# A change to a kernel

A Trainium2 kernel in raw Bass. Each change is traced through the code before it is run; then its result is given, and at the end why.

## The inputs

From the reference program:

~~~python
kernel_name = 'mk_gps_d2_gnn_r8_627e7e'
~~~

The reference program's inputs, by name, type and shape:

~~~text
x: float32 [1250, 512]
src: int32 [40000]
dst: int32 [40000]
edge_attr_64: float32 [40000, 64]
L0_gnn_W_l: float32 [512, 512]
L0_gnn_b_l: float32 [512]
L0_gnn_W_r: float32 [512, 512]
L0_gnn_gamma: float32 [512]
L0_gnn_beta: float32 [512]
L0_mix_W_qk: float32 [1024, 512]
L0_ffn_attn_norm_w: float32 [512]
L0_ffn_wq: float32 [512, 512]
L0_ffn_wk: float32 [512, 512]
L0_ffn_wv: float32 [512, 512]
L0_ffn_wo: float32 [512, 512]
L0_ffn_ffn_norm_w: float32 [512]
L0_ffn_router_w: float32 [512, 8]
L0_ffn_w1: float32 [8, 512, 2048]
L0_ffn_w2: float32 [8, 2048, 512]
L1_gnn_u: float32 [1, 16]
L1_gnn_W1: float32 [576, 1024]
L1_gnn_b1: float32 [1024]
L1_gnn_W2: float32 [1024, 512]
L1_gnn_b2: float32 [512]
L1_mix_w_qkv: float32 [512, 1536]
L1_mix_proj_mat: float32 [8, 64, 64]
L1_mix_w_proj: float32 [512, 512]
L1_mix_b_proj: float32 [512]
L1_ffn_router_w: float32 [512, 8]
L1_ffn_w1: float32 [8, 512, 256]
L1_ffn_b1: float32 [8, 256]
L1_ffn_w2: float32 [8, 256, 512]
L1_ffn_b2: float32 [8, 512]
~~~

## The kernel

This version passes the check below. Parts that the changes do not touch are left out, as marked.

~~~python
from contextlib import ExitStack
import concourse.bass as bass
from concourse import mybir
F32 = mybir.dt.float32
FR = mybir.dt.float32r
BF = mybir.dt.bfloat16
F16 = mybir.dt.float16
I32 = mybir.dt.int32
U32 = mybir.dt.uint32
ALU = mybir.AluOpType
ACT = mybir.ActivationFunctionType
AX = mybir.AxisListType
N = 1250
D = 512
P = 125
NT = 10
NE = 40000
NST = 40
KT = 8
CH = [(0, 418), (418, 416), (834, 416)]
GROUPS = ((0, 384), (384, 128), (512, 384), (896, 384))
EXP_ROWS = 1280
CAP = 512
SLAB = 1024
NSTG = 3
NSPL = 3
BIG = float(2 ** 33)
C5 = [(0, 500), (500, 500), (1000, 250)]
class Queue:
    def __init__(self, sem):
        self.sem, self.chain = sem, False
        self.n = 0
        self.items = []
        self.stack = []
        self.seen = {}
        self.pending = []
        self.regs = {}
    def op(self, fn, after=(), inc=True, sem=None, dma=None):
        waits = list(after) + self.pending
        self.pending = []
        if self.chain and self.n:
            waits.append((self.sem, self.n))
        need = {}
        for s, v in waits:
# ... lines 45 to 59 left out
        return (self.sem, self.n)
    def last(self):
        if self.items and self.items[-1][0] == "op" and self.items[-1][3] is None:
            k, w, f, _, _ = self.items[-1]
            self.items[-1] = (k, w, f, self.sem, 1)
            self.n += 1
        return (self.sem, self.n)
    def load(self, names, flags):
        self.flush()
        self.items.append(("load", list(zip(names, flags))))
    def begin_if(self, flag, idle=None):
        self.flush()
        self.stack.append(((self.items, self.n, dict(self.seen), flag, idle), []))
        self.items = []
# ... lines 74 to 80 left out
        skip = [(d.sem, d.n - k, k) for d, k in skipped.items()]
# ... lines 82 to 86 left out
    def flush(self):
        if self.pending:
            todo = [(s, v) for s, v in self.pending if self.seen.get(s, 0) < v]
            for s, v in todo:
                self.seen[s] = max(v, self.seen.get(s, 0))
            self.pending = []
            self.items.append(("wait", todo))
    def emit(self, e, items=None):
        for it in self.items if items is None else items:
# ... lines 96 to 120 left out
    def __init__(self, sem):
        self.sem, self.n = sem, 0
class Ring:
    def __init__(self, bufs):
        self.bufs, self.i = bufs, 0
        self.free = [[] for _ in bufs]
        self.held = [False for _ in bufs]
    def get(self):
        assert not all(self.held)
        while self.held[self.i % len(self.bufs)]:
            self.i += 1
        j = self.i % len(self.bufs)
        self.i += 1
        self.held[j] = True
        return j, self.bufs[j], self.free[j]
    def put(self, j, toks):
        self.free[j] = list(toks)
        self.held[j] = False
def build(nc, a, out):
    ctx = ExitStack()
    def sem(name):
        return ctx.enter_context(nc.semaphore(name))
    pe = Queue(sem("s_pe"))
# ... lines 144 to 149 left out
    def stream(name):
        s = Stream(sem(name))
        streams.append(s)
        return s
    def alloc(st, name, shape, dt):
        return st.enter_context(nc.sbuf_tensor(name, shape, dt))
    def mm(o, l, r, start, stop, after=(), inc=False, skip=False):
        return pe.op(lambda e: nc.tensor.matmul(o, l, r, start=start, stop=stop, skip_group_check=skip),
                     after, inc)
    def mm3(o, A, B, first, last, after=(), inc=False, skip=False):
        mm(o, A[0], B[0], first, False, after, skip=skip)
        mm(o, A[0], B[1], False, False, skip=skip)
        return mm(o, A[1], B[0], False, last, inc=inc, skip=skip)
    def mm2(o, A, b, first, last, after=(), inc=False, skip=False):
        mm(o, A[0], b, first, False, after, skip=skip)
        return mm(o, A[1], b, False, last, inc=inc, skip=skip)
    def transp(o, i, idn, after=(), inc=False):
        return pe.op(lambda e: nc.tensor.transpose(o, i, idn), after, inc)
    def tt(o, x, y, op, after=(), q=None):
        return (q or dve).op(lambda e: e.tensor_tensor(o, x, y, op), after)
    def ts(o, x, s1, s2, op0, op1=None, after=(), q=None):
        if op1 is None:
            return (q or dve).op(lambda e: e.tensor_scalar(o, x, s1, None, op0), after)
        return (q or dve).op(lambda e: e.tensor_scalar(o, x, s1, s2, op0, op1), after)
    def stt(o, x, s, y, op0, op1, after=()):
        return dve.op(lambda e: e.scalar_tensor_tensor(o, x, s, y, op0, op1), after)
    def copy(o, x, after=(), q=None):
        return (q or dve).op(lambda e: e.tensor_copy(o, x), after)
    def acopy(o, x, after=()):
        return act.op(lambda e: e.copy(o, x), after)
    def actv(o, x, func, after=(), bias=0.0, scale=1.0, accum=None):
        if accum is None:
            return act.op(lambda e: e.activation(o, x, func, bias=bias, scale=scale), after)
        return act.op(lambda e: e.activation(o, x, func, bias=bias, scale=scale, accum_out=accum), after)
    def memset(o, v, q=None, after=()):
        return (q or pool).op(lambda e: e.memset(o, v), after)
    def recip(o, x, after=()):
        return dve.op(lambda e: e.reciprocal(o, x), after)
    def reduce(o, x, op, after=(), negate=False):
        return dve.op(lambda e: e.tensor_reduce(o, x, AX.X, op, negate=negate), after)
    def dma(o, i, st, after=(), q=None):
        return (q or sp).op(lambda e: e.dma_start(o, i), after, dma=st)
    def rows125(o, i, st, after=()):
        dma(o[0:120], i[0:120], st, after)
        return dma(o[120:125], i[120:125], st, after)
    def split(hi, lo, src, after=(), q=None):
        t = acopy(hi, src, after)
        return tt(lo, src, hi.bitcast(F32), ALU.subtract, [t, *after], q=q)
    def barrier():
        toks = [q.last() for q in engines if q.n or q.items]
        toks = [t for t in toks if t[1]] + [(s.sem, s.n) for s in streams if s.n]
        for q in engines:
            q.pending = list(toks)
    def chained(on):
        for q in (act, dve, pool):
            if q.chain and not on and q.n:
                q.pending = q.pending + [(q.sem, q.n)]
            q.chain = on
    XR = alloc(ctx, "XR", [128, NT, D], F32)
    WST = alloc(ctx, "WST", [128, NSTG, SLAB], F32)
    WH = alloc(ctx, "WH", [128, NSPL, SLAB], FR)
    WL = alloc(ctx, "WL", [128, NSPL, SLAB], FR)
    ident = alloc(ctx, "ident", [128, 128], F32)
# ... lines 213 to 221 left out
    Xs = nc.dram_tensor("Xs", (8 * EXP_ROWS, D), F32, kind="Internal").ap()
    Ys = nc.dram_tensor("Ys", (8 * EXP_ROWS, D), F32, kind="Internal").ap()
    AG = nc.dram_tensor("AG", (N, 64), F32, kind="Internal").ap()
    X1 = nc.dram_tensor("X1", (N, D), F32, kind="Internal").ap()
    PS = ctx.enter_context(nc.psum_tensor("PS", [128, 8, 512], F32))
    banks = [PS[:, i, :] for i in range(8)]
    s_in = stream("d_in")
    s_z = [Stream(sem(f"d_z{i}")) for i in range(2)]
    class Slab:
        def __init__(self, i, tok):
            self.i, self.k, self.tok = i, i % NSPL, [tok]
        def part(self, off, kt, n):
            return [(WH[:, self.k, off + t * n:off + (t + 1) * n], WL[:, self.k, off + t * n:off + (t + 1) * n])
                    for t in range(kt)]
    class Slabs:
        def __init__(self, pieces):
            self.pieces = pieces
            self.loaded = self.cut = self.used = 0
            self.dtok, self.ctok = {}, {}
            self.stage_free = [[] for _ in range(NSTG)]
            self.free = [[] for _ in range(NSPL)]
            self.busy = [False] * NSPL
# ... lines 244 to 259 left out
        def split(self):
            i = self.cut
            while self.loaded <= i:
                self.load()
            j, k = i % NSTG, i % NSPL
            assert not self.busy[k]
            self.busy[k] = True
            t = split(WH[:, k, :], WL[:, k, :], WST[:, j, :], [self.dtok[i], *self.free[k]])
            self.stage_free[j] = [t]
            self.ctok[i] = t
            self.cut += 1
            while self.loaded < i + NSTG and self.loaded < len(self.pieces):
                self.load()
        def ahead(self):
            while self.cut < min(self.used + 1, len(self.pieces)) and not self.busy[self.cut % NSPL]:
                self.split()
        def next(self):
            i = self.used
            while self.cut <= i:
                self.split()
            self.used += 1
            self.ahead()
            return Slab(i, self.ctok[i])
        def done(self, s, toks):
            self.free[s.k] = list(toks)
            self.busy[s.k] = False
            self.ahead()
    w_st = [Stream(sem(f"d_w{j}")) for j in range(NSTG)]
    def rowtiles(w):
        return w.rearrange("(k p) n -> p k n", p=128)
    def expert_slabs(w1, w2, e, F):
        s = [[(0, rowtiles(w1[e][:, 256 * c:256 * (c + 1)]))] for c in range(F // 256)]
        return s + [[(0, rowtiles(w2[e][256 * c:256 * (c + 1), :]))] for c in range(F // 256)]
# ... lines 293 to 320 left out
    for _ in range(NSTG):
        main_a.load()
    def tile_stats(i, after):
        return dve.op(lambda e: e.bn_stats(st6[0:P, i, :], XR[0:P, i, :]), after)
    def norm_stats(t):
        for i in range(NT):
            t = dve.op(lambda e, i=i: e.bn_aggr(mv[0:P, i, :], st6[0:P, i, :]), [t])
        t = actv(rstd[0:P, :], mv[0:P, :, 1], ACT.Sqrt, [t, t_zf], bias=eps[0:P, :])
        return recip(rstd[0:P, :], rstd[0:P, :], [t])
    def normed(o, i, after=()):
        return ts(o, XR[0:P, i, :], mv[0:P, i, 0:1], rstd[0:P, i:i + 1], ALU.subtract, ALU.mult, after)
    def to_fm(src, ring, after):
        j, b, w = ring.get()
        for c in range(4):
            t = transp(b[:, 128 * c:128 * c + P], src[:, 128 * c:128 * (c + 1)], ident[0:P, 0:P],
                       [*after, *w], inc=c == 3)
        return j, b.rearrange("p (c n) -> p c n", c=4)[:, :, 0:P], t
    def elu1(ps, n, hi, lo, tmp, after, parts=128):
        j, t3, w = tmp.get()
        x, y = t3[0:parts, 0, 0:n], t3[0:parts, 1, 0:n]
        t = ts(x, ps, 0.0, None, ALU.min, None, [*after, *w])
        t = actv(x, x, ACT.Exp, [t])
        t_ps = stt(y, ps, 0.0, x, ALU.max, ALU.add, [t])
        t = split(hi, lo, y, [t_ps, *after])
        tmp.put(j, [t])
        return t_ps, t
    def query(c5, Wq, X, wt, Q, free, tmp, ring):
        h = c5 % 2
        o = 2 * P * c5
        for m in range(4):
            j, bk, w = ring.get()
            for k in range(4):
                t = mm3(bk[:, 0:2 * P], Wq[m][k], (X[0][:, k, o:o + 2 * P], X[1][:, k, o:o + 2 * P]),
                        k == 0, k == 3, [*w, *wt], inc=k == 3)
            t_ps, t_q = elu1(bk[:, 0:2 * P], 2 * P, Q[0][h][:, m, :], Q[1][h][:, m, :], tmp, [t, *free[h]])
            ring.put(j, [t_ps])
        return t_q
    def mcols(sA, sB):
        r = []
        for s in (sA, sB):
            W = s.part(0, 4, 256)
            for m in range(2):
                r.append([(x[:, 128 * m:128 * (m + 1)], y[:, 128 * m:128 * (m + 1)]) for x, y in W])
        return r
    ph = ExitStack()
# ... lines 366 to 380 left out
    t_e = rows125(v3(ints[1]), e3(a["dst"]), s_e)
    t_b = memset(onesB[:], 1.0)
    f_free = [[], []]
    def find(b, t):
        f = flt[b % 2]
        t1 = ts(f[0:P, 0, :], dstf[0:P, :], float(P * b), None, ALU.is_ge, None, [t, *f_free[b % 2]])
        t2 = stt(f[0:P, 1, :], dstf[0:P, :], float(P * (b + 1)), f[0:P, 0, :], ALU.is_lt, ALU.mult, [t1])
        t = reduce(fl[0:P, b, :], v3(f[:, 1, :]), ALU.max, [t2])
        f_free[b % 2] = [t]
        return t
# ... lines 391 to 395 left out
    ring = Ring(banks)
# ... lines 397 to 422 left out
    ZR = alloc(mx, "ZR", [128, 128], FR)
# ... lines 424 to 428 left out
    ring = Ring(banks[5:8])
# ... lines 430 to 433 left out
    def kv_step(i, t_k):
        k2 = i % 2
        for c in range(4):
            cs = slice(128 * c, 128 * (c + 1))
            A = (kth[k2][0:P, cs], ktl[k2][0:P, cs])
            mm3(PS[:, c, :], A, (xnh[0:P, i, :], xnl[0:P, i, :]), i == 0, i == NT - 1, [t_k])
            t = mm2(PS[:, 4, 2 * c:2 * c + 2], A, onesR[0:P, :], False, i == NT - 1, inc=c == 3, skip=True)
        kt_free[k2] = [t]
        return t
# ... lines 443 to 446 left out
        j, bk, w = ring.get()
# ... lines 448 to 468 left out
    ring = ring2
    j, bk, w = ring.get()
# ... lines 471 to 479 left out
    for c5 in range(5):
# ... lines 481 to 483 left out
        for h in range(2):
# ... lines 485 to 487 left out
            for c in range(4):
                A = (qth[c5 % 2][:, c, P * h:P * (h + 1)], qtl[c5 % 2][:, c, P * h:P * (h + 1)])
                t = mm3(bk2[0:P, 0:2], A, (ksh[:, c, :], ksl[:, c, :]), c == 0, c == 3, [*w, *w2, t_now, t_kv],
                        inc=c == 3)
            for c in range(4):
                A = (qth[c5 % 2][:, c, P * h:P * (h + 1)], qtl[c5 % 2][:, c, P * h:P * (h + 1)])
# ... lines 494 to 504 left out
    ring = Ring(banks)
    for half in range(2):
# ... lines 507 to 524 left out
    ZB = alloc(ed, "ZB", [128, 512], BF)
    ZF = alloc(ed, "ZF", [128, D], F32)
# ... lines 527 to 563 left out
    AC = [(0, 512), (512, 512), (1024, 226)]
    def part(b, c):
        return PS[0:P, 3 * (b % 2) + c, :]
    def idle(q, b, x):
        if q is pe:
            return lambda e: nc.tensor.matmul(part(b, 0)[:, 0:2], ZB[0:P, 0:P], ZB[0:P, 0:2], start=False, stop=False,
                                              skip_group_check=True)
        if q is act:
            return lambda e: e.copy(scr[act][0:1, 45 * b + x:45 * b + x + 1], ZB[0:1, 0:1])
        if q in scr:
            return lambda e: e.memset(scr[q][0:1, 45 * b + x:45 * b + x + 1], 0.0)
        return None
    def soft_split(hi, lo, src, after, w):
        j, f, wf = pf.get()
        shape = src.shape
        n = shape[1] if len(shape) == 2 else shape[1] * shape[2]
        f = f[0:shape[0], 0:n]
        if len(shape) == 3:
            f = f.rearrange("p (c n) -> p c n", c=shape[1])
        t1 = acopy(f, src, [*after, *wf])
        t2 = acopy(hi, src, [*after, *w])
        t3 = tt(lo, f, hi.bitcast(F32), ALU.subtract, [t1, t2, *w], q=pool)
        pf.put(j, [t3])
        return t2, t3
# ... lines 588 to 590 left out
        toks = []
# ... lines 592 to 716 left out
    ring = Ring(banks)
    s_x1 = Stream(sem("d_x1"))
    x1v = X1.rearrange("(t p) d -> p t d", p=P)
    for m in range(4):
# ... lines 721 to 723 left out
        t = dve.op(lambda e, m=m: e.bn_aggr(bmv[:, m, :], bst[:, m, :, :].rearrange("p a b -> p (a b)")), [t2])
    t = actv(bsc[:, :, 0], bmv[:, :, 1], ACT.Sqrt, [t], bias=eps[:, :])
    t = recip(bsc[:, :, 0], bsc[:, :, 0], [t])
    t = tt(bsc[:, :, 1], bsc[:, :, 0], vec[:, 4:8], ALU.mult, [t])
    t = tt(bsc[:, :, 0], bmv[:, :, 0], bsc[:, :, 1], ALU.mult, [t])
    t = tt(bsc[:, :, 2], vec[:, 8:12], bsc[:, :, 0], ALU.subtract, [t])
    for m in range(4):
        t = ts(hpart[:, m, :], hpart[:, m, :], bsc[:, m, 1:2], bsc[:, m, 2:3], ALU.mult, ALU.add, [t])
    for i in range(NT):
        j, bk, w = ring.get()
        for m in range(4):
            t4 = transp(bk[0:P, 128 * m:128 * (m + 1)], hpart[:, m, P * i:P * (i + 1)], ident[:], [t, *w],
                        inc=m == 3)
        t5 = tt(XR[0:P, i, :], XR[0:P, i, :], bk[0:P, :], ALU.add, [t4])
# ... lines 738 to 743 left out
    ph = ExitStack()
    aTh = alloc(ph, "aTh", [128, 4, N], FR)
    aTl = alloc(ph, "aTl", [128, 4, N], FR)
    cosT = alloc(ph, "cosT", [128, N], F32)
    sinT = alloc(ph, "sinT", [128, N], F32)
    swp = alloc(ph, "swp", [128, 128], FR)
    identR = alloc(ph, "identR", [128, 128], FR)
    sel = alloc(ph, "sel", [128, 2, 128], FR)
    half = alloc(ph, "half", [128, 2, 128], BF)
    masks = alloc(ph, "masks", [128, 4, 2, P + 1], BF)
    mxc = alloc(ph, "mxc", [128, 2, NT, 3], F32)
    mneg = alloc(ph, "mneg", [128, 2, NT], FR)
# ... lines 756 to 762 left out
    def row(v):
        return v.rearrange("(o n) -> o n", o=1).to_broadcast([128, v.shape[0]])
# ... lines 765 to 771 left out
    t_n = norm_stats(t_st)
    def inv_root(o, x, after, scale=1.0):
        t = actv(o, x, ACT.Sqrt, after, bias=eps[0:P, :], scale=scale)
        return recip(o, o, [t])
    t = tt(rr[0:P, :, 1], mv[0:P, :, 1], rstd[0:P, :], ALU.mult, [t_n])
    t = tt(rr[0:P, :, 1], rr[0:P, :, 1], rstd[0:P, :], ALU.mult, [t])
    t_rr = inv_root(rr[0:P, :, 0], rr[0:P, :, 1], [t])
    toks = [normed(XR[0:P, i, :], i, [t_x1, t_n]) for i in range(NT)]
    ring = Ring(banks)
    stages = []
    for i in range(NT + 2):
        if i < NT:
            jx, bx, wx = xtmp.get()
            t = stt(bx[0:P, :], XR[0:P, i, :], rr[0:P, i, 0:1], anw[0:P, :], ALU.mult, ALU.mult,
                    [t_rr, t_ca, toks[i], *wx])
            j, src, t = to_fm(bx[0:P, :], ring, [t])
            xtmp.put(jx, [t])
            stages.append((j, src, t))
        if i >= 2:
            j, src, t = stages[i - 2]
            rs = slice(P * (i - 2), P * (i - 1))
            ring.put(j, [split(aTh[:, :, rs], aTl[:, :, rs], src, [t])])
    copy(swp[:], csw[:], [t_ca])
    copy(identR[:], ident[:])
    copy(sel[:], cse[:, 2:4, :], [t_ca])
    copy(half[:], cse[:, 0:2, :], [t_ca])
    copy(masks[:], cmk[:], [t_ca])
    barrier()
    pre.close()
    qh = [alloc(ph, f"qh{i}", [128, N], FR) for i in range(2)]
    ql = [alloc(ph, f"ql{i}", [128, N], FR) for i in range(2)]
    kh = [alloc(ph, f"kh{i}", [128, N], FR) for i in range(2)]
    kl = [alloc(ph, f"kl{i}", [128, N], FR) for i in range(2)]
    mrow = alloc(ph, "mrow", [128, N], FR)
    vh = alloc(ph, "vh", [128, NT, 192], FR)
    vl = alloc(ph, "vl", [128, NT, 192], FR)
    oh = alloc(ph, "oh", [128, N], FR)
    ol = alloc(ph, "ol", [128, N], FR)
    E_r = Ring([alloc(ph, f"E{i}", [128, 500], F32) for i in range(4)])
    num = alloc(ph, "num", [128, 500], F32)
    den = alloc(ph, "den", [128, 500], F32)
    P_r = Ring([(alloc(ph, f"Ph{i}", [128, 500], FR), alloc(ph, f"Pl{i}", [128, 500], FR)) for i in range(3)])
    U_r = Ring([(alloc(ph, "uh", [128, 2 * P], FR), alloc(ph, "ul", [128, 2 * P], FR))])
    memset(mrow[:].bitcast(F32), 0.0, q=dve)
    memset(vh[:, :, 64:128].bitcast(F32), 1.0, q=dve)
    t_v1 = memset(vl[:, :, 64:128].bitcast(F32), 0.0, q=dve)
    ring = Ring(banks[0:6])
    acc = Ring(banks[6:8])
    set_free = [[], []]
    v_free, o_free, nd_free = [t_v1], [], []
    LAG = 3
    class Pair:
        def __init__(self, p):
            self.p, self.z = p, p % 2
            self.toks = []
            self.t_m, self.t_r = [None, None], [None, None]
            self.x1 = self.x2 = None
            self.step = 0
            self.vb = self.t_v = None
            self.t_o = {}
    STEPS = [(z, 2 * P * c) for z in range(2) for c in range(5)]
    def project_qk(w):
        n = 2 * P
        i = w.step
        w.step += 1
        x0 = x2 = None
        if i == 0:
            w.s1 = main_a.next()
        if i < len(STEPS):
            z, o = STEPS[i]
            Wz = w.s1.part(512 * z, 4, 128)
            j, bk, wt = ring.get()
            for k in range(4):
                t = mm3(bk[:, 0:n], Wz[k], (aTh[:, k, o:o + n], aTl[:, k, o:o + n]), k == 0, k == 3,
                        [*wt, *w.s1.tok], inc=k == 3)
            if i == len(STEPS) - 1:
                main_a.done(w.s1, [t])
        if w.x2 is not None:
            z2, o2, j4, r2, t3 = w.x2
            H, L = ((qh, ql), (kh, kl))[z2]
            cs = slice(o2, o2 + n)
            t3 = split(H[w.z][:, cs], L[w.z][:, cs], r2[:, 0:n], [t3, *set_free[w.z]])
            w.toks = [act.last(), t3]
            E_r.put(j4, [t3])
        if w.x1 is not None:
            z1, o1, ju, uh, ul, t_u, j3, r1, t1 = w.x1
            j2, bk2, w2 = ring.get()
            mm(bk2[:, 0:n], swp[:], uh[:], True, False, [*w2, t_u])
            t_s = mm(bk2[:, 0:n], swp[:], ul[:], False, True, inc=True)
            U_r.put(ju, [t_s])
            j4, r2, w4 = E_r.get()
            t2 = tt(r2[:, 0:n], bk2[:, 0:n], sinT[:, o1:o1 + n], ALU.mult, [t_s, *w4])
            ring.put(j2, [t2])
            t3 = tt(r2[:, 0:n], r1[:, 0:n], r2[:, 0:n], ALU.add, [t1, t2], q=pool)
            E_r.put(j3, [t3])
            x2 = (z1, o1, j4, r2, t3)
        if i < len(STEPS):
            ju, (uh, ul), wu = U_r.get()
            t_u = split(uh[:], ul[:], bk[:, 0:n], [t, *wu])
            j3, r1, w3 = E_r.get()
            t1 = tt(r1[:, 0:n], bk[:, 0:n], cosT[:, o:o + n], ALU.mult, [t_u, *w3])
            ring.put(j, [t1])
            x0 = (z, o, ju, uh, ul, t_u, j3, r1, t1)
        w.x1, w.x2 = x0, x2
    def project_v(w, i):
        if i == 0:
            w.s2 = main_a.next()
        if i % 4 == 0:
            w.vb = acc.get()
        j, bk, wt = w.vb
        c = i % 4
        Wv = w.s2.part(0, 4, 128)
        for k in range(4):
            t = mm3(bk[0:P, 128 * c:128 * (c + 1)],
                    (aTh[:, k, P * i:P * (i + 1)], aTl[:, k, P * i:P * (i + 1)]), Wv[k],
                    k == 0, k == 3, [*wt, *w.s2.tok], inc=k == 3)
        if c == 3 or i == NT - 1:
            m = c + 1
            src = bk[0:P, 0:128 * m].rearrange("p (c a f) -> p c a f", a=2, f=64)
            o = slice(i - c, i + 1)
            dst = [x[0:P, o, :].rearrange("p c (a f) -> p c a f", f=64)[:, :, 0::2, :] for x in (vh, vl)]
            w.t_v = split(dst[0], dst[1], src, [t, *v_free])
            acc.put(j, [w.t_v])
    def project_o(w, i):
        nonlocal o_free
        W = w.s2.part(512, 1, 512)[0]
        j, bk, wt = ring.get()
        t = mm3(bk[0:P, :], (oh[:, P * i:P * (i + 1)], ol[:, P * i:P * (i + 1)]), W, True, True,
                [*wt, w.t_o[i // 4]], inc=True)
        t2 = tt(XR[0:P, i, :], XR[0:P, i, :], bk[0:P, :], ALU.add, [t])
        ring.put(j, [t2])
        o_free = [t]
        if w.p == 3:
            j, bk, wt = ring.get()
            w.t_sq = actv(bk[0:P, :], XR[0:P, i, :], ACT.Square, [t2, *wt], accum=ssq[0:P, i:i + 1])
            ring.put(j, [w.t_sq])
        if i == NT - 1:
            main_a.done(w.s2, [t])
    def row_max(w, h, i, c):
        o = 500 * c
        nk = P * (i + 1)
        n = min(500, nk - o)
        ne = n + n % 2
        diag = nk - o <= 500
        hs = slice(64 * h, 64 * h + 64)
        j, bk, wt = ring.get()
        t = mm(bk[0:P, 0:ne], qh[w.z][hs, P * i:P * (i + 1)], kh[w.z][hs, o:o + ne], True, not diag,
               [*wt, *w.toks], inc=not diag)
        if diag:
            z = i % 2
            d = P * i - z - o
            for x in range(2):
                t = mm(bk[0:P, d:d + P + 1], half[hs, x, 0:P], masks[hs, z, x, :], False, x == 1, inc=x == 1)
        w.t_m[h] = reduce(mxc[0:P, h, i, c:c + 1], bk[0:P, 0:n], ALU.max, [t])
        ring.put(j, [w.t_m[h]])
    def max_row(w, h):
        t = reduce(mneg[0:P, h, :], mxc[0:P, h, :, :], ALU.max, [w.t_m[h]], negate=True)
        r = 64 * h + 32 * w.z
        for (o, n) in C5:
            j, bk, wt = ring.get()
            for c in range(n // P):
                t2 = mm(bk[0:1, (P + 1) * c:(P + 1) * (c + 1)], mneg[0:P, h, o // P + c:o // P + c + 1],
                        identR[0:P, 0:P + 1], True, True, [*wt, t], inc=P * (c + 1) == n, skip=True)
            src = bk[0:1, 0:(P + 1) * (n // P)].rearrange("p (c n) -> p c n", n=P + 1)[:, :, 0:P]
            w.t_r[h] = acopy(mrow[r:r + 1, o:o + n].rearrange("p (c n) -> p c n", n=P), src,
                             [t2, t_v1, *set_free[w.z]])
            ring.put(j, [w.t_r[h]])
    def weights_of(w, u):
        c, h, kt = u
        o, n = C5[c]
        z = kt % 2
        q0 = max(o, P * kt - z)
        m = o + n - q0
        hs = slice(64 * h, 64 * h + 64)
        j, bk, wt = ring.get()
        ks, qs = slice(P * kt, P * (kt + 1)), slice(q0, o + n)
        mm(bk[0:P, 0:m], kh[w.z][hs, ks], qh[w.z][hs, qs], True, False, [*wt, *w.toks, w.t_r[h]], skip=True)
        mm(bk[0:P, 0:m], sel[hs, w.z, 0:P], mrow[hs, qs], False, False, skip=True)
        if P * kt >= o:
            for x in range(2):
                mm(bk[0:P, 0:P + 1], half[hs, x, 0:P], masks[hs, 2 + z, x, :], False, False, skip=True)
        mm(bk[0:P, 0:m], kh[w.z][hs, ks], ql[w.z][hs, qs], False, False, skip=True)
        t = mm(bk[0:P, 0:m], kl[w.z][hs, ks], qh[w.z][hs, qs], False, True, inc=True, skip=True)
        je, ex, we = E_r.get()
        jp, (hi, lo), wp = P_r.get()
        t_e = actv(ex[0:P, 0:m], bk[0:P, 0:m], ACT.Exp, [t, *we], scale=0.125)
        ring.put(j, [t_e])
        t_h = acopy(hi[0:P, 0:m], ex[0:P, 0:m], [t_e, *wp])
        t_l = tt(lo[0:P, 0:m], ex[0:P, 0:m], hi[0:P, 0:m].bitcast(F32), ALU.subtract, [t_e, t_h, *wp],
                 q=pool if kt % 4 == 3 else dve)
        E_r.put(je, [t_l])
        return (u, q0 - o, m, jp, hi, lo, t_l)
    todo = []
    def apply_weights(w, x):
        u, d, m, jp, hi, lo, t_l = x
        c, h, kt = u
        o, n = C5[c]
        if kt == 0:
            w.acc = acc.get()
        ja, bk, wt = w.acc
        last = kt == (o + n) // P - 1
        vs = slice(64 * h, 64 * h + 128)
        t = mm3(bk[:, d:d + m], (vh[0:P, kt, vs], vl[0:P, kt, vs]), (hi[0:P, 0:m], lo[0:P, 0:m]), kt == 0, last,
                [*wt, t_l, w.t_v, t_v1], inc=True, skip=True)
        P_r.put(jp, [t])
        if not last:
            return
        rs, rd = slice(64 * h, 64 * h + 64), slice(64 - 64 * h, 128 - 64 * h)
        acopy(num[rs, 0:n], bk[rs, 0:n], [t, *nd_free])
        t2 = acopy(den[rs, 0:n], bk[rd, 0:n], [t, *nd_free])
        acc.put(ja, [t2])
        if h == 0:
            return
        def piece(x0):
            nonlocal nd_free
            cs = slice(x0, x0 + 2 * P)
            t3 = recip(den[:, cs], den[:, cs], [t2])
            t3 = tt(num[:, cs], num[:, cs], den[:, cs], ALU.mult, [t3])
            os = slice(o + x0, o + x0 + 2 * P)
            t3 = copy(oh[:, os], num[:, cs], [t3, *o_free])
            t3 = tt(ol[:, os], num[:, cs], oh[:, os].bitcast(F32), ALU.subtract, [t3])
            w.t_o[c] = t3
            nd_free = [t3]
        todo.extend(lambda x0=x0: piece(x0) for x0 in range(0, n, 2 * P))
        ready.append([4, range(4 * c, 4 * c + n // P)])
    UNITS = [(c, h, kt) for c, (o, n) in enumerate(C5) for h in range(2) for kt in range((o + n) // P)]
    JOBS = [(h, i, c) for h in range(2) for i in range(NT) for c in range((P * (i + 1) + 499) // 500)]
    ready = []
    def prepare(w):
        r = [(2.0, lambda: project_qk(w)) for _ in range(len(STEPS) + 2)]
        r += [(0.7, lambda x=x: row_max(w, *x)) for x in JOBS]
        return r
    cur = Pair(0)
    for i in range(len(STEPS) + 2):
        project_qk(cur)
        if i < NT:
            project_v(cur, i)
    for x in JOBS:
        row_max(cur, *x)
    max_row(cur, 0)
    max_row(cur, 1)
    for p in range(4):
        nxt = Pair(p + 1) if p < 3 else None
        fill = prepare(nxt) if nxt else []
        share = sum(x for x, _ in fill) / (len(UNITS) + 8)
        due = 0.0
        outs = []
        flight = []
        for u in UNITS:
            flight.append(weights_of(cur, u))
            due += share
            while fill and due >= fill[0][0]:
                due -= fill[0][0]
                fill.pop(0)[1]()
            for x in ready:
                x[0] -= 1
            while ready and ready[0][0] <= 0:
                outs += list(ready.pop(0)[1])
            if outs:
                project_o(cur, outs.pop(0))
            if len(flight) >= LAG:
                apply_weights(cur, flight.pop(0))
                if todo:
                    todo.pop(0)()
        while flight:
            apply_weights(cur, flight.pop(0))
            if fill:
                fill.pop(0)[1]()
        t = pe.last()
        set_free[cur.z] = [t]
        v_free = [t]
        while todo:
            todo.pop(0)()
        while ready:
            outs += list(ready.pop(0)[1])
        if nxt is None:
            for i in outs:
                project_o(cur, i)
            t_sq = cur.t_sq
            break
        n = len(fill)
        for i in range(NT):
            while len(fill) * NT > n * (NT - 1 - i):
                fill.pop(0)[1]()
            if i == 4:
                max_row(nxt, 0)
            if outs and i >= 2:
                project_o(cur, outs.pop(0))
            if i == 0:
                while len(outs) > 8:
                    project_o(cur, outs.pop(0))
            project_v(nxt, i)
        max_row(nxt, 1)
        cur = nxt
    barrier()
    ph.close()
    def experts(tag, slabs, layer, t_stats, each):
        first = layer == 0
        F = 2048 if first else 256
        FT = F // 128
        rows = EXP_ROWS if first else CAP
        groups = GROUPS if first else GROUPS[0:2]
        w1, w2 = (a["L0_ffn_w1"], a["L0_ffn_w2"]) if first else (a["L1_ffn_w1"], a["L1_ffn_w2"])
        ph = ExitStack()
        sx = stream(f"d_{tag}x")
# ... lines 1077 to 1100 left out
        if first:
            dma(nw[:], row(a["L0_ffn_ffn_norm_w"]), sx)
        t_in = dma(rwF[:], a["L0_ffn_router_w" if first else "L1_ffn_router_w"].rearrange(
            "(c p) e -> p c e", p=128), sx)
        iot8 = cons[0:P, 0:8].rearrange("p (o e) -> p o e", o=1).to_broadcast([P, NT, 8])
# ... lines 1106 to 1108 left out
        if first:
            t_s = inv_root(rr[0:P, :, 0], ssq[0:P, :], [t_stats], scale=1.0 / D)
        else:
            t_s = norm_stats(t_stats)
        t_rw = split(rwh[:], rwl[:], rwF[:], [t_in])
        t_tri = copy(triB[:], cons[:, 128:256], [t_in])
        ring = Ring(banks[3:8])
        t_u = []
        for i in range(NT):
            if first:
                t_u.append(stt(un[0:P, i, :], XR[0:P, i, :], rr[0:P, i, 0:1], nw[0:P, :], ALU.mult, ALU.mult,
                               [t_s, t_in]))
            else:
                t_u.append(normed(un[0:P, i, :], i, [t_s]))
        ready = []
        for i in range(NT + 2):
            if i < NT:
# ... lines 1126 to 1128 left out
                ring.put(j, [t3])
                ready.append((jg, tgh, tgl, t3))
            if i >= 2:
                jg, tgh, tgl, t3 = ready[i - 2]
                for c in range(4):
                    t = mm3(PS[0:P, 0, 8 * (i - 2):8 * (i - 1)], (tgh[:, c, 0:P], tgl[:, c, 0:P]),
                            (rwh[:, c, :], rwl[:, c, :]), c == 0, c == 3, [t3, t_rw], inc=c == 3)
                tg.put(jg, [t])
        lg = PS[0:P, 0, 0:80].rearrange("p (t e) -> p t e", e=8)
        def col(k):
            return sm[0:P, k, :]
        def wide(x):
            return x.rearrange("p (t o) -> p t o", o=1).to_broadcast([P, NT, 8])
        chained(True)
        if first:
            reduce(col(0), lg, ALU.max, [t])
            t = tt(pr[0:P], lg, wide(col(0)), ALU.subtract)
            t = actv(pr[0:P], pr[0:P], ACT.Exp, [t])
            reduce(col(1), pr[0:P], ALU.add, [t])
            recip(col(2), col(1))
# ... lines 1149 to 1192 left out
        for g, (g0, _) in enumerate(groups):
# ... lines 1194 to 1216 left out
        ring = Ring(banks)
# ... lines 1218 to 1222 left out
        def fetch(e, g):
            n = st["n"]
            st["n"] += 1
            k2 = n % 2
            r0, size = rows * e + groups[g][0], groups[g][1]
            nt = size // 128
            t = dma(xg[k2][:, 0:nt, :], Xs[r0:r0 + size, :].rearrange("(t p) d -> p t d", p=128), s_xg[k2],
                    st["xg"][k2])
            return n, k2, nt, r0, t
        def turn(f):
# ... lines 1233 to 1243 left out
            return t2
        def run(e, f, t_g, sl, nxt=None):
            n, k2, nt, r0, _ = f
            gs = 128 * nt
# ... lines 1248 to 1346 left out
    ph = ExitStack()
# ... lines 1348 to 1371 left out
    ring = Ring(banks)
# ... lines 1373 to 1389 left out
        j, bk, w = ring.get()
# ... lines 1391 to 1393 left out
        src = bk[0:64, :].rearrange("p (c n) -> p c n", c=4)[:, 0:m, 0:P]
        cs = slice(4 * P * g, 4 * P * g + P * m)
        t2 = split(eTh[0:64, cs].rearrange("p (c n) -> p c n", c=m), eTl[0:64, cs].rearrange("p (c n) -> p c n", c=m),
                   src, [t, t_e0])
# ... lines 1398 to 1401 left out
        for half in range(2):
# ... lines 1403 to 1455 left out
    vh = [alloc(kst, f"vh1{i}", [128, 4, 130], FR) for i in range(2)]
    vl = [alloc(kst, f"vl1{i}", [128, 4, 130], FR) for i in range(2)]
# ... lines 1458 to 1461 left out
        t_v1 = memset(vl[i][:, :, 128:130].bitcast(F32), 0.0)
# ... lines 1463 to 1467 left out
    ring = Ring(banks[4:8])
    def fold(H, L):
        for half in range(2):
            s = main_b.next()
            W = s.part(0, 2, 512)
# ... lines 1473 to 1487 left out
    Wv = sA.part(0, 2, 512) + sB.part(0, 2, 512)
    wtok = sA.tok + sB.tok
    kt_free = [[t_v1], [t_v1]]
    def kv1_step(i, toks):
        k2 = i % 2
        for p in range(4):
            cs = slice(128 * p, 128 * (p + 1))
            t = mm3(PS[:, p, 0:130], (kth[k2][0:P, cs], ktl[k2][0:P, cs]), (vh[k2][0:P, p, :], vl[k2][0:P, p, :]),
                    i == 0, i == NT - 1, toks, inc=p == 3)
        kt_free[k2] = [t]
        return t
    prev = None
    for i in range(NT):
        k2 = i % 2
        A = [(yTh[:, k, P * i:P * (i + 1)], yTl[:, k, P * i:P * (i + 1)]) for k in range(4)]
        j, bk, w = ring.get()
# ... lines 1504 to 1507 left out
        j, bk, w = ring.get()
# ... lines 1509 to 1512 left out
        t_v = split(vh[k2][0:P, :, 0:128], vl[k2][0:P, :, 0:128], bk[0:P, :].rearrange("p (c n) -> p c n", c=4),
                    [t, *kt_free[k2]])
# ... lines 1515 to 1524 left out
    last = t
# ... lines 1526 to 1535 left out
    ring = ring2
# ... lines 1537 to 1541 left out
    def mixed(i, toks):
        h, c2 = i % 2, (i // 2) % 2
        j, bk, w = ring.get()
        j2, bk2, w2 = ring.get()
        for c in range(4):
            A = (qth[c2][:, c, P * h:P * (h + 1)], qtl[c2][:, c, P * h:P * (h + 1)])
            mm3(bk[0:P, 128 * c:128 * (c + 1)], A, (kvh[:, c, :], kvl[:, c, :]), True, True, [*w, *w2, *toks])
            t = mm3(bk2[0:P, 2 * c:2 * c + 2], A, (ksh[:, c, :], ksl[:, c, :]), True, True, inc=c == 3)
        t2 = recip(zr[0:P, i, :], bk2[0:P, 0:8], [t])
        ring.put(j2, [t2])
        jo, on, wo_ = o_r.get()
# ... lines 1553 to 1556 left out
    def out1(x, i):
        _, jo, on, t3 = x
        j, src, t = to_fm(on[0:P, :], ring, [t3])
        o_r.put(jo, [t])
        jt, (th, tl), wt = oT.get()
        t2 = split(th[:, :, 0:P], tl[:, :, 0:P], src, [t, *wt])
        ring.put(j, [t2])
        return jt, th, tl, t2
    def out2(x, i):
        jt, th, tl, t2 = x
        j, bk, w = ring.get()
        for c in range(4):
            t = mm3(bk[0:P, :], (th[:, c, 0:P], tl[:, c, 0:P]), Wo[c], c == 0, c == 3, [*w, t2, *wtok], inc=c == 3)
        oT.put(jt, [t])
        t = tt(XR[0:P, i, :], XR[0:P, i, :], bk[0:P, :], ALU.add, [t])
        ring.put(j, [t])
        return tile_stats(i, [t])
# ... lines 1574 to 1600 left out
    def _(e):
        sp.emit(e)
    @block.scalar
    def _(e):
        act.emit(e)
    @block.vector
    def _(e):
        dve.emit(e)
    @block.gpsimd
    def _(e):
        pool.emit(e)
    @block.tensor
    def _(e):
        pe.emit(e)
    ctx.close()
def constants():
# ... lines 1617 to 1639 left out
    masks = full.reshape(4, 2, 64, P + 1).transpose(2, 0, 1, 3)
    sel = np.zeros((128, 4, 128), f)
# ... lines 1642 to 1647 left out
    return {
        "c_ident": np.eye(128, dtype=f),
        "c_swap": np.eye(128, dtype=f)[r ^ 1],
        "c_iota": np.tile(np.arange(N, dtype=np.float16), (128, 1)),
# ... lines 1652 to 1658 left out
_INS = ["x", "src", "dst", "edge_attr_64", "L0_ffn_wq", "L0_ffn_wk", "L0_ffn_wv", "L0_ffn_wo", "L0_ffn_router_w",
# ... lines 1660 to 1662 left out
_VECTORS = ["L0_gnn_b_l", "L0_gnn_gamma", "L0_gnn_beta", "L1_gnn_b1", "L1_ffn_b1"]
_TRANSPOSED = {"WlT": "L0_gnn_W_l", "WrT": "L0_gnn_W_r", "WqkT": "L0_mix_W_qk", "WqkvT": "L1_mix_w_qkv"}
def kernel(**inputs):
# ... lines 1666 to 1678 left out
    aps = {n: nc.dram_tensor("in_" + n, v.shape, _mybir.dt.from_np(v.dtype), kind="ExternalInput").ap()
           for n, v in arrays.items()}
    out = nc.dram_tensor("out_x", (N, D), F32, kind="ExternalOutput").ap()
# ... lines 1682 to 1685 left out
~~~

## The check

Each version is built for the chip and then run in the instruction-level simulator with its race detector on. The run must end, and the outputs must be finite and agree with the reference within bounds. A version can fail by a data race, a semaphore race, a deadlock, NaN or inf, wrong values, a read of memory that it has not written, or a refusal by the build. The simulator fills memory that was never written with NaN and refuses most reads of bytes that still belong to an earlier tile.

## Change 1, to the kernel above

~~~diff
--- before.py
+++ after.py
@@ -807,16 +807,16 @@
     vl = alloc(ph, "vl", [128, NT, 192], FR)
     oh = alloc(ph, "oh", [128, N], FR)
     ol = alloc(ph, "ol", [128, N], FR)
-    E_r = Ring([alloc(ph, f"E{i}", [128, 500], F32) for i in range(4)])
+    E_r = Ring([alloc(ph, f"E{i}", [128, 504], F32) for i in range(4)])
     num = alloc(ph, "num", [128, 500], F32)
     den = alloc(ph, "den", [128, 500], F32)
-    P_r = Ring([(alloc(ph, f"Ph{i}", [128, 500], FR), alloc(ph, f"Pl{i}", [128, 500], FR)) for i in range(3)])
+    P_r = Ring([(alloc(ph, f"Ph{i}", [128, 504], FR), alloc(ph, f"Pl{i}", [128, 504], FR)) for i in range(3)])
     U_r = Ring([(alloc(ph, "uh", [128, 2 * P], FR), alloc(ph, "ul", [128, 2 * P], FR))])
     memset(mrow[:].bitcast(F32), 0.0, q=dve)
     memset(vh[:, :, 64:128].bitcast(F32), 1.0, q=dve)
     t_v1 = memset(vl[:, :, 64:128].bitcast(F32), 0.0, q=dve)
-    ring = Ring(banks[0:6])
-    acc = Ring(banks[6:8])
+    ring = Ring(banks[0:5])
+    acc = Ring(banks[5:8])
     set_free = [[], []]
     v_free, o_free, nd_free = [t_v1], [], []
     LAG = 3
@@ -827,9 +827,9 @@
             self.t_m, self.t_r = [None, None], [None, None]
             self.x1 = self.x2 = None
             self.step = 0
-            self.vb = self.t_v = None
-            self.t_o = {}
-    STEPS = [(z, 2 * P * c) for z in range(2) for c in range(5)]
+            self.vx = self.t_v = None
+            self.t_o, self.acc = {}, {}
+    STEPS = [(z, 2 * P * c) for c in range(5) for z in range(2)]
     def project_qk(w):
         n = 2 * P
         i = w.step
@@ -874,24 +874,33 @@
             x0 = (z, o, ju, uh, ul, t_u, j3, r1, t1)
         w.x1, w.x2 = x0, x2
     def project_v(w, i):
+        n = 2 * P
         if i == 0:
             w.s2 = main_a.next()
-        if i % 4 == 0:
-            w.vb = acc.get()
-        j, bk, wt = w.vb
-        c = i % 4
-        Wv = w.s2.part(0, 4, 128)
-        for k in range(4):
-            t = mm3(bk[0:P, 128 * c:128 * (c + 1)],
-                    (aTh[:, k, P * i:P * (i + 1)], aTl[:, k, P * i:P * (i + 1)]), Wv[k],
-                    k == 0, k == 3, [*wt, *w.s2.tok], inc=k == 3)
-        if c == 3 or i == NT - 1:
-            m = c + 1
-            src = bk[0:P, 0:128 * m].rearrange("p (c a f) -> p c a f", a=2, f=64)
-            o = slice(i - c, i + 1)
-            dst = [x[0:P, o, :].rearrange("p c (a f) -> p c a f", f=64)[:, :, 0::2, :] for x in (vh, vl)]
+        x0 = None
+        if i < 5:
+            Wv = w.s2.part(0, 4, 128)
+            o = n * i
+            j, bk, wt = acc.get()
+            for k in range(4):
+                t = mm3(bk[:, 0:n], Wv[k], (aTh[:, k, o:o + n], aTl[:, k, o:o + n]), k == 0, k == 3,
+                        [*wt, *w.s2.tok], inc=k == 3)
+            je, f, we = E_r.get()
+            t2 = acopy(f[:, 0:n], bk[:, 0:n], [t, *we])
+            acc.put(j, [t2])
+            x0 = (i, je, f, t2)
+        if w.vx is not None:
+            i1, je, f, t2 = w.vx
+            j, bk, wt = acc.get()
+            for c in range(2):
+                t = transp(bk[0:P, 128 * c:128 * (c + 1)], f[:, P * c:P * (c + 1)], ident[:], [*wt, t2], inc=c == 1)
+            E_r.put(je, [t])
+            src = bk[0:P, 0:256].rearrange("p (c a f) -> p c a f", a=2, f=64)
+            dst = [x[0:P, 2 * i1:2 * i1 + 2, :].rearrange("p c (a f) -> p c a f", f=64)[:, :, 0::2, :]
+                   for x in (vh, vl)]
             w.t_v = split(dst[0], dst[1], src, [t, *v_free])
             acc.put(j, [w.t_v])
+        w.vx = x0
     def project_o(w, i):
         nonlocal o_free
         W = w.s2.part(512, 1, 512)[0]
@@ -936,51 +945,70 @@
             w.t_r[h] = acopy(mrow[r:r + 1, o:o + n].rearrange("p (c n) -> p c n", n=P), src,
                              [t2, t_v1, *set_free[w.z]])
             ring.put(j, [w.t_r[h]])
+    UNITS = [(0, [(0, 0)]), (0, [(1, 0)]), (0, [(0, 2), (1, 2)]), (0, [(0, 1), (0, 3)]), (0, [(1, 1), (1, 3)])]
+    UNITS += [(1, [(0, kt)]) for kt in range(5)] + [(1, [(1, 0)]), (1, [(0, 6), (1, 6)]), (1, [(0, 5), (0, 7)])]
+    UNITS += [(1, [(1, kt)]) for kt in range(1, 5)] + [(1, [(1, 5), (1, 7)])]
+    UNITS += [(2, [(0, kt), (1, kt)]) for kt in range(NT)]
+    LASTS = {}
+    for c, parts in UNITS:
+        for h, kt in parts:
+            LASTS[c, h] = kt
     def weights_of(w, u):
-        c, h, kt = u
+        c, parts = u
         o, n = C5[c]
-        z = kt % 2
-        q0 = max(o, P * kt - z)
-        m = o + n - q0
-        hs = slice(64 * h, 64 * h + 64)
         j, bk, wt = ring.get()
-        ks, qs = slice(P * kt, P * (kt + 1)), slice(q0, o + n)
-        mm(bk[0:P, 0:m], kh[w.z][hs, ks], qh[w.z][hs, qs], True, False, [*wt, *w.toks, w.t_r[h]], skip=True)
-        mm(bk[0:P, 0:m], sel[hs, w.z, 0:P], mrow[hs, qs], False, False, skip=True)
-        if P * kt >= o:
-            for x in range(2):
-                mm(bk[0:P, 0:P + 1], half[hs, x, 0:P], masks[hs, 2 + z, x, :], False, False, skip=True)
-        mm(bk[0:P, 0:m], kh[w.z][hs, ks], ql[w.z][hs, qs], False, False, skip=True)
-        t = mm(bk[0:P, 0:m], kl[w.z][hs, ks], qh[w.z][hs, qs], False, True, inc=True, skip=True)
+        pieces = []
+        x0 = 0
+        for h, kt in parts:
+            z = kt % 2
+            q0 = max(o, P * kt - z)
+            m = o + n - q0
+            hs = slice(64 * h, 64 * h + 64)
+            ks, qs = slice(P * kt, P * (kt + 1)), slice(q0, o + n)
+            dst = bk[0:P, x0:x0 + m]
+            mm(dst, kh[w.z][hs, ks], qh[w.z][hs, qs], True, False, [*wt, *w.toks, w.t_r[h]], skip=True)
+            mm(dst, sel[hs, w.z, 0:P], mrow[hs, qs], False, False, skip=True)
+            if P * kt >= o:
+                for x in range(2):
+                    mm(bk[0:P, x0:x0 + P + 1], half[hs, x, 0:P], masks[hs, 2 + z, x, :], False, False, skip=True)
+            mm(dst, kh[w.z][hs, ks], ql[w.z][hs, qs], False, False, skip=True)
+            t = mm(dst, kl[w.z][hs, ks], qh[w.z][hs, qs], False, True, inc=True, skip=True)
+            pieces.append((h, kt, q0 - o, m, x0))
+            x0 += m
         je, ex, we = E_r.get()
         jp, (hi, lo), wp = P_r.get()
-        t_e = actv(ex[0:P, 0:m], bk[0:P, 0:m], ACT.Exp, [t, *we], scale=0.125)
+        t_e = actv(ex[0:P, 0:x0], bk[0:P, 0:x0], ACT.Exp, [t, *we], scale=0.125)
         ring.put(j, [t_e])
-        t_h = acopy(hi[0:P, 0:m], ex[0:P, 0:m], [t_e, *wp])
-        t_l = tt(lo[0:P, 0:m], ex[0:P, 0:m], hi[0:P, 0:m].bitcast(F32), ALU.subtract, [t_e, t_h, *wp],
-                 q=pool if kt % 4 == 3 else dve)
+        t_h = acopy(hi[0:P, 0:x0], ex[0:P, 0:x0], [t_e, *wp])
+        t_l = tt(lo[0:P, 0:x0], ex[0:P, 0:x0], hi[0:P, 0:x0].bitcast(F32), ALU.subtract, [t_e, t_h, *wp])
         E_r.put(je, [t_l])
-        return (u, q0 - o, m, jp, hi, lo, t_l)
+        return (c, pieces, jp, hi, lo, t_l)
     todo = []
     def apply_weights(w, x):
-        u, d, m, jp, hi, lo, t_l = x
-        c, h, kt = u
+        nonlocal nd_free
+        c, pieces, jp, hi, lo, t_l = x
         o, n = C5[c]
-        if kt == 0:
-            w.acc = acc.get()
-        ja, bk, wt = w.acc
-        last = kt == (o + n) // P - 1
-        vs = slice(64 * h, 64 * h + 128)
-        t = mm3(bk[:, d:d + m], (vh[0:P, kt, vs], vl[0:P, kt, vs]), (hi[0:P, 0:m], lo[0:P, 0:m]), kt == 0, last,
-                [*wt, t_l, w.t_v, t_v1], inc=True, skip=True)
+        done = []
+        for h, kt, d, m, x0 in pieces:
+            if kt == 0:
+                w.acc[h] = (*w.acc[0][0:3], n) if c == 2 and h else (*acc.get(), 0)
+            ja, bk, wt, y = w.acc[h]
+            last = kt == LASTS[c, h]
+            vs = slice(64 * h, 64 * h + 128)
+            t = mm3(bk[:, y + d:y + d + m], (vh[0:P, kt, vs], vl[0:P, kt, vs]),
+                    (hi[0:P, x0:x0 + m], lo[0:P, x0:x0 + m]), kt == 0, last, [*wt, t_l, w.t_v, t_v1], inc=True,
+                    skip=True)
+            if last:
+                done.append(h)
         P_r.put(jp, [t])
-        if not last:
-            return
-        rs, rd = slice(64 * h, 64 * h + 64), slice(64 - 64 * h, 128 - 64 * h)
-        acopy(num[rs, 0:n], bk[rs, 0:n], [t, *nd_free])
-        t2 = acopy(den[rs, 0:n], bk[rd, 0:n], [t, *nd_free])
-        acc.put(ja, [t2])
-        if h == 0:
+        for h in done:
+            ja, bk, wt, y = w.acc[h]
+            rs, rd = slice(64 * h, 64 * h + 64), slice(64 - 64 * h, 128 - 64 * h)
+            acopy(num[rs, 0:n], bk[rs, y:y + n], [t, *nd_free])
+            t2 = acopy(den[rs, 0:n], bk[rd, y:y + n], [t, *nd_free])
+            if c < 2 or h:
+                acc.put(ja, [t2])
+        if 1 not in done:
             return
         def piece(x0):
             nonlocal nd_free
@@ -993,27 +1021,28 @@
             w.t_o[c] = t3
             nd_free = [t3]
         todo.extend(lambda x0=x0: piece(x0) for x0 in range(0, n, 2 * P))
-        ready.append([4, range(4 * c, 4 * c + n // P)])
-    UNITS = [(c, h, kt) for c, (o, n) in enumerate(C5) for h in range(2) for kt in range((o + n) // P)]
-    JOBS = [(h, i, c) for h in range(2) for i in range(NT) for c in range((P * (i + 1) + 499) // 500)]
+        ready.append([3, range(4 * c, 4 * c + n // P)])
     ready = []
     def prepare(w):
-        r = [(2.0, lambda: project_qk(w)) for _ in range(len(STEPS) + 2)]
-        r += [(0.7, lambda x=x: row_max(w, *x)) for x in JOBS]
+        r = []
+        for c in range(6):
+            r += [(2.0, lambda: project_qk(w)) for _ in range(2)]
+            if c:
+                r += [(0.7, lambda h=h, i=i, x=x: row_max(w, h, i, x)) for i in (2 * c - 2, 2 * c - 1)
+                      for h in range(2) for x in range((P * (i + 1) + 499) // 500)]
         return r
     cur = Pair(0)
-    for i in range(len(STEPS) + 2):
-        project_qk(cur)
-        if i < NT:
-            project_v(cur, i)
-    for x in JOBS:
-        row_max(cur, *x)
+    fill = prepare(cur)
+    for i in range(6):
+        for _ in range((len(fill) + 5 - i) // (6 - i)):
+            fill.pop(0)[1]()
+        project_v(cur, i)
     max_row(cur, 0)
     max_row(cur, 1)
     for p in range(4):
         nxt = Pair(p + 1) if p < 3 else None
         fill = prepare(nxt) if nxt else []
-        share = sum(x for x, _ in fill) / (len(UNITS) + 8)
+        share = sum(x for x, _ in fill) / (len(UNITS) - 1)
         due = 0.0
         outs = []
         flight = []
@@ -1049,19 +1078,18 @@
                 project_o(cur, i)
             t_sq = cur.t_sq
             break
-        n = len(fill)
-        for i in range(NT):
-            while len(fill) * NT > n * (NT - 1 - i):
-                fill.pop(0)[1]()
+        while fill:
+            fill.pop(0)[1]()
+        for i in range(6):
+            if i == 3:
+                max_row(nxt, 0)
             if i == 4:
-                max_row(nxt, 0)
-            if outs and i >= 2:
-                project_o(cur, outs.pop(0))
-            if i == 0:
-                while len(outs) > 8:
+                max_row(nxt, 1)
+            for _ in range(2):
+                if outs:
                     project_o(cur, outs.pop(0))
             project_v(nxt, i)
-        max_row(nxt, 1)
+        assert not outs
         cur = nxt
     barrier()
     ph.close()
~~~

### Trace

1. The hunks, in order.
 - Allocation: `E{i}`, `Ph{i}` and `Pl{i}` grow from 500 to 504 columns. `ring` shrinks to banks 0-4 and `acc` grows to banks 5-7.
 - `Pair`: `vb` becomes `vx`, and a dict `acc` appears. `STEPS` becomes chunk-major.
 - `project_v`: computes V feature-major in five 250-column pieces, copies each to an E buffer and transposes it one call later.
 - `UNITS`, `LASTS`, `weights_of`: one unit may carry two (h, kt) pieces packed in one bank.
 - `apply_weights`: takes the pieces in turn; for chunk 2 both heads share one accumulator bank, head 1 at offset `y = n`.
 - `prepare`, prologue and boundary: `row_max` jobs are interleaved with `project_qk`, and the output projection is drained two per trip.

2. Space. Ten buffers grow by 16 bytes per partition, 160 bytes in all. Widest packed unit: `(0, [(0, 1), (0, 3)])` gives kt=1 q0=124, m=376 and kt=3 q0=374, m=126, total 502. `(1, [(0, 5), (0, 7)])` gives 376+126=502. Chunk 2 gives 250+250, and kt=9 gives 126+126. All stay within 504 columns and a 512-column bank. Offsets 250, 376 and 126 are even.

3. Do the units cover every tile? Chunk 0, head 0: 0, 2, 1, 3; head 1: 0, 2, 1, 3. Chunk 1, head 0: 0-4, 6, 5, 7; head 1: 0, 6, 1-4, 5, 7. Chunk 2: 0-9 twice. `LASTS` is 3, 7 and 9 for both heads, each met once and last. kt=0 always comes first and spans the whole chunk, so the reordered tiles land on written columns.

4. Packed scores in `weights_of`: the second piece's first matmul has start True. Could it spoil the first piece? The Trainium skill's PSUM page says such a matmul clears the bank's written bits but not its data. Piece 0 has already issued its final matmul (`kl` by `qh`), and nothing accumulates on it again. TensorE matmuls finish in program order, so the `t` from the last piece covers both before `ACT.Exp`. This packing is harmless.

5. Ring holds. `acc`: chunk 0 takes two banks for heads 0 and 1, both are put before chunk 1 takes two, and chunk 2 takes one; three suffice. At the pair's end `if c < 2 or h: acc.put` frees the shared one once. E buffers: `project_qk` holds at most two across its body and `project_v` one, of four. `P_r`: two in flight plus the new one, of three. No assert fires.

6. Early `row_max`. With chunk-major `STEPS`, the calls at c=1 are steps 2 and 3, whose x2 stage splits steps 0 and 1, so q and k columns 0-249 exist. `row_max` for i=0,1 reads at most 250 columns. At c=2 columns reach 499 and i=2 reads 376, i=3 reads 500. At c=3 they reach 749, and i=4 reads to 626, i=5 to 750. At c=5, steps 8 and 9 are split by calls 10 and 11, giving 1250, which i=9 needs. `w.toks` is the latest pair of tokens at each point, waited on by the matmul. Covered.

7. New V path. f[:, 0:250] is written on all 128 partitions by `acopy`. The transposes take f[:, 0:125] and f[:, 125:250] against `ident[:]`, giving [125, 128], and wait on `t2` and the bank's tokens. `E_r.put(je, [t])` follows them. The destination rows 2*i1 and 2*i1+1 run 0-9 over i1=0..4, flushed at i=5, and the split waits on `v_free`, set from `pe.last()`. The ones columns 64:128 are not touched.

8. Slabs and outputs. Indices: cur.s2=1 (slot 1), nxt.s1=2, nxt.s2=3 (slot 0, freed when step 9 ended). The next slot 1 use needs cur's `project_o` at i=9. Six trips of two drain up to twelve, so `assert not outs` holds. `ready` at 3 gives both `piece` calls time to run: one pops in the same trip, one in the next, and the projection comes at the third. `w.t_o` is set by then.

9. Does the shared accumulator of chunk 2 keep its sums? `w.acc[h] = (*w.acc[0][0:3], n) if c == 2 and h` puts head 0 at columns 0-249 and head 1 at 250-499 of one bank. Both outputs cover all 128 partitions. Each calls `mm3(..., kt == 0, last, ...)`, with no dependence on `y`.
 - Unit kt=0, head 0: start True clears the bank's bits and writes 0-249; two more matmuls add.
 - Unit kt=0, head 1: start True at 250-499. By the PSUM page the zero region is the whole 2 KiB bank on the quadrants written, so the bits of 0-249 go clear too.
 - Unit kt=1, head 0: start False on 0-249. The bits are clear, so the `vh` by `hi` matmul overwrites the partial sum from kt=0, then sets the bits; the two correction terms add.
 - kt=2 to 9: bits stay set and the rest adds correctly. Head 1 never meets a later start and is complete.
 `skip=True` passes `skip_group_check`, so the group check named by that flag is off.

10. Size of that loss. For queries 1000-1249, head 0 of each of the four pairs drops keys 0-124 from both numerator and the ones-column denominator. `recip(den)` and the multiply then give a finite, normalised average over the remaining keys, about a ninth of them missing for these rows. That result goes through `project_o` into `XR`, and on to the router and experts. Every term here is a hi/lo split meant for near-fp32 accuracy, and a changed routing choice would enlarge the difference. The denominators stay positive, so no inf appears.

11. Anything earlier? Bank reads by ScalarE wait on `t` of the last matmul, `num` and `den` wait on `nd_free`, and each bank's next user waits on the ring tokens. The `done` loop reads head 0 and head 1 of the shared bank after the same `t`. No unordered access was found in the printed lines. The internals of `emit` and `load` are left out.

12. Weighing. Step 9 is certain on every schedule, since TensorE order fixes it, and raises no error by itself. The other places close. The forecast is a run that ends with finite but wrong outputs: the chunk 2 accumulator loses the first key tile of head 0.

Verdict before the run: it gives wrong values (chance of passing: 4 in 100).

### Result

The version failed with a data race.

~~~text
PsumBankConflict: PSUM bank conflict (core 0): PE WRITE(PS) and the earlier PE WRITE(PS) both use PSUM bank 0, partitions 0-31, and nothing orders them: the earlier instruction is PE instruction #4069 and engine PE is only synchronized with PE instructions through #4039. PSUM collision: two Tensor Engine matmuls from different row tiles (stationary operands at SBUF partitions 0 and 64, tiling mode 64x128) write the same PSUM bank quadrant (partitions 0-124 and 0-124) without ordering. The PE array runs different row tiles of one tiling mode concurrently; on trn2 this is NRT error 1004 (PSUM_COLLISION) at 4 or more fp32 columns per matmul and silently wrong sums at 1-2 columns.
Prior Instruction I-67330 :  PE Matmult out=[dt.float32@PS_set:[[4096, 125], [1, 250]]] in=[dt.float32r@qh0_set+250:[[1250, 64], [1, 250]], dt.float32r@kl0_set+250:[[1250, 64], [1, 125]]] start_tensor_calc=False stop_tensor_calc=True tile_size=(64, 128) tile_position=(0, 0)  update:S[s_pe]++1
Current Instruction I-67331 :  PE Matmult out=[dt.float32@PS_set+250:[[4096, 125], [1, 250]]] in=[dt.float32r@qh0_set+80250:[[1250, 64], [1, 250]], dt.float32r@kh0_set+80250:[[1250, 64], [1, 125]]] start_tensor_calc=True stop_tensor_calc=False tile_size=(64, 128) tile_position=(64, 0) 
~~~

## Trying a fix

The message sets two TensorE writes to `PS` bank 0 side by side. I-67330, earlier instruction #4069, is the final `kl` matmul of head 0 on row tile 0; I-67331 is the start matmul of head 1 on row tile 64, at column 250. Offsets 250 and 80250 = 64*1250+250 identify `(0, [(0, 2), (1, 2)])`. `hs` sets the row tile, and different row tiles run concurrently, so step 4's completion order does not protect the bank. The mixed entries of `UNITS` set this off, also `(0, 6), (1, 6)` and all of chunk 2. A repair must pack only one head per bank; waiting between heads would hold up the queue. Step 9's shared accumulator is wrong too, and once heads are separate, ScalarE would read head 0 during head 1's writes. Separate banks mend both.

~~~diff
--- before.py
+++ after.py
@@ -946,8 +946,8 @@
                              [t2, t_v1, *set_free[w.z]])
             ring.put(j, [w.t_r[h]])
-    UNITS = [(0, [(0, 0)]), (0, [(1, 0)]), (0, [(0, 2), (1, 2)]), (0, [(0, 1), (0, 3)]), (0, [(1, 1), (1, 3)])]
-    UNITS += [(1, [(0, kt)]) for kt in range(5)] + [(1, [(1, 0)]), (1, [(0, 6), (1, 6)]), (1, [(0, 5), (0, 7)])]
-    UNITS += [(1, [(1, kt)]) for kt in range(1, 5)] + [(1, [(1, 5), (1, 7)])]
-    UNITS += [(2, [(0, kt), (1, kt)]) for kt in range(NT)]
+    UNITS = [(0, [(h, kt)]) for kt in (0, 2) for h in range(2)] + [(0, [(h, 1), (h, 3)]) for h in range(2)]
+    for h in range(2):
+        UNITS += [(1, [(h, kt)]) for kt in (0, 1, 2, 3, 4, 6)] + [(1, [(h, 5), (h, 7)])]
+    UNITS += [(2, [(h, kt), (h, kt + 1)]) for h in range(2) for kt in range(0, NT, 2)]
     LASTS = {}
     for c, parts in UNITS:
@@ -992,5 +992,5 @@
         for h, kt, d, m, x0 in pieces:
             if kt == 0:
-                w.acc[h] = (*w.acc[0][0:3], n) if c == 2 and h else (*acc.get(), 0)
+                w.acc[h] = (*acc.get(), 0)
             ja, bk, wt, y = w.acc[h]
             last = kt == LASTS[c, h]
@@ -1007,6 +1007,5 @@
             acopy(num[rs, 0:n], bk[rs, y:y + n], [t, *nd_free])
             t2 = acopy(den[rs, 0:n], bk[rd, y:y + n], [t, *nd_free])
-            if c < 2 or h:
-                acc.put(ja, [t2])
+            acc.put(ja, [t2])
         if 1 not in done:
             return
~~~

Every packed bank now holds one head, hence one row tile, and each accumulator has a bank of its own, so no start clears an open sum and no ScalarE read meets a write there. Units rise from 28 to 30, the widest stays at 502 columns, and at most two of three `acc` banks are held. Head 1 still finishes each chunk. The remaining risk is a fault in the reordered V path or in left-out lines that the stop at bank 0 hid. Chance of passing: 87 in 100.

The patched version passed the check.

The run confirms that one head per packed bank passes; it was not run on a chip. The patch cures the fault: `hs` is now the same for both writers of a bank. It gives up packing across heads and the bank shared in chunk 2, with 30 units for 28. The sentence that a repair must pack only one head per bank is too strict: a wait of head 1's first matmul on head 0's last one would order the two writes as well, though that was not tried. The accumulator hunk was not tested alone: with the heads in sequence, its separate bank mainly keeps ScalarE's read of head 0 away from head 1's writes.

## Why change 1 failed

The rule that decides is on the PSUM page of the Trainium skill: matmuls from different row tiles may not write one bank × quadrant at once, and software must order them. Disjoint columns do not help.

The waits of head 1's first matmul are `[*wt, *w.toks, w.t_r[h]]`, and none is the `t` of head 0's last one. Before the change one `(c, h, kt)` had a bank to itself, and a reused bank waited on `t_e`. A chip would be harmed too: the page measured error 1004 at four or more columns, and 250 are written here.

The trace in hindsight. Step 4 went wrong. It examined exactly this packing and called it harmless because "TensorE matmuls finish in program order". That served for the written bits and the read by `ACT.Exp`, but it never asked which array rows each piece uses. The printed `hs = slice(64 * h, 64 * h + 64)` beside a unit with both heads answers that. Step 11, "No unordered access was found", inherits the error.

Step 9's fault is real by the PSUM page, but it is no row-tile conflict, since both heads' operands `vh[0:P, kt, vs]` and `hi[0:P, ...]` start at partition 0. No run showed it, because the check stopped first in chunk 0. The patched version does not have it: `w.acc[h] = (*acc.get(), 0)` gives each head its own bank, and head 0 of chunk 2 ends before head 1 starts.

Step 12 therefore ranked a later fault first, and its "The other places close" is false. Step 5 also undercounts the E buffers: for i from 1 to 4 `project_v` gets a new one before it puts the previous one, so it holds two for a moment. With two held by `project_qk` in the prologue that makes four of four, so its conclusion that no assert fires still stands.

To carry over. When a change packs several matmul outputs into one PSUM bank, compare the start partitions of their operands. If they fall in different row tiles of one tiling mode and the outputs share a quadrant of that bank, look for a wait or an explicit drain between the writes, even where the columns are disjoint.
